# A change to a kernel

A Trainium2 kernel in raw Bass. Each change is traced through the code before it is run; then its result is given, and at the end why.

## The inputs

The reference program's inputs, by name, type and shape:

~~~text
x: float32 [8, 1024, 1024]
ctx_512: float32 [8, 64, 256]
L0_xattn_Wq: float32 [1024, 1024]
L0_xattn_Wkv_expand: float32 [2048, 256]
L0_xattn_Wout: float32 [1024, 1024]
L0_ffn_weight: bfloat16 [1024, 1024]
~~~

## The kernel

This version passes the check below. Parts that the changes do not touch are left out, as marked.

~~~python
from contextlib import ExitStack
import concourse.bass as bass
from concourse import mybir
F32 = mybir.dt.float32
F16 = mybir.dt.float16
BF16 = mybir.dt.bfloat16
U32 = mybir.dt.uint32
ALU = mybir.AluOpType
ACT = mybir.ActivationFunctionType
AX = mybir.AxisListType
ROWS_MAX = bass.bass_isa.ReduceOp.max
P = 128
HD = 64
LN_EPS = 1e-5
E4M3_MAX = 448.0
AMAX_TO = 2.0 ** 13
M_SCALE = 2.0 ** -20
# ... lines 18 to 23 stand in the diff
ROUND_LEAST = 1.5 * 2.0 ** 14
EXPONENT_BITS = 0x7F800000
HALF_BIT = 0x00400000
MASKED = -3.0e38
def xattn_ffn_kernel(nc, x, ctx, Wq, Wkv, Wout, Wffn, out):
    B, S, H = x.shape
    SK, L = ctx.shape[1:]
    NH = H // HD
    NP = NH // 2
    CT = H // P
    LT = L // P
    TB = S // P
    T = B * TB
    KEYS = B * SK
    HALF = 512
    assert SK == HD and NP == CT and KEYS == HALF and TB == 8
    x_rows = x.rearrange("b s h -> (b s) h")
    out_rows = out.rearrange("b s h -> (b s) h")
    with ExitStack() as scope:
        def sb(name, shape, dt):
            return scope.enter_context(nc.sbuf_tensor(name, shape, dt))
        def sem(name):
            return scope.enter_context(nc.semaphore(name))
        x1_dram = nc.dram_tensor("x1_scratch", [T * P, H], F32, kind="Internal").ap()
        kv_dram = nc.dram_tensor("kv_scratch", [2, P, 2 * NP, KEYS], F16, kind="Internal").ap()
        wq_stack = sb("wq_stack", [P, NH, H], F16)
        wo_t = sb("wo_t", [P, 2, NP, H], F16)
        m_buf = sb("m_buf", [P, 2, CT, H], F16)
        n_buf = sb("n_buf", [P, 2, NP, H], F16)
        k_hilo = sb("k_hilo", [P, NH, SK], F16)
        k_lohi = sb("k_lohi", [P, NH, SK], F16)
        v_diag = sb("v_diag", [P, 2, NP, P], F16)
        w8_raw = sb("w8_raw", [P, CT, H], BF16)
        tile_space = sb("tile_space", [P, 13, H], F32)
        xa = [tile_space[:, i, :] for i in (0, 1)]
        xr = [tile_space[:, i, :] for i in (2, 3)]
# ... lines 60 to 70 left out
        xt_buf = [halves(i) for i in (5, 8)]
# ... lines 72 to 78 left out
        amax4 = sb("amax4", [P, 4], F32)
        wout_sums = sb("wout_sums", [P, CT], F32)
        amax4_all = sb("amax4_all", [P, 4], F32)
        to_f16 = sb("to_f16", [P, 4], F32)
        from_f16 = sb("from_f16", [P, 4], F32)
        score_scale = sb("score_scale", [P, 1], F32)
        out_scale = sb("out_scale", [P, 1], F32)
        small = sb("small", [P, 16], F32)
# ... lines 87 to 95 left out
        hmax = sb("hmax", [P, NH], F32)
# ... lines 97 to 107 left out
        ps_s = scope.enter_context(nc.psum_tensor("ps_s", [P, H], F32))
        ps_o = scope.enter_context(nc.psum_tensor("ps_o", [P, H], F32))
        ps_x = scope.enter_context(nc.psum_tensor("ps_x", [P, H], F32))
        ps_p = scope.enter_context(nc.psum_tensor("ps_p", [P, H], F32))
        def flat(t):
            return t[:].rearrange("p a b c -> p (a b c)")
        wq_f = flat(m_buf).bitcast(F32).rearrange("p (j c) -> p j c", c=H)
# ... lines 115 to 130 stand in the diff
            return wq_stack[:].rearrange("p (j e) c -> p e j c", e=2)[:, e]
        const_made = sem("const_made")
        diag_zeroed = sem("diag_zeroed")
        got_ctx = sem("got_ctx")
        got_wkv = [sem(f"got_wkv{q}") for q in range(4)]
        got_wq = [sem(f"got_wq{i}") for i in range(4)]
# ... lines 137 to 142 stand in the diff
        wout_sum = sem("wout_sum")
        amax_rows = sem("amax_rows")
# ... lines 145 to 155 stand in the diff
        got_k = sem("got_k")
        got_v = sem("got_v")
        got_xa = [sem("got_xa0"), sem("got_xa1")]
        got_xr = [sem("got_xr0"), sem("got_xr1")]
# ... lines 160 to 164 left out
        x_turned = sem("x_turned")
# ... lines 166 to 168 left out
        grow_full = [sem("grow_full0"), sem("grow_full1")]
        grow_hi = [sem("grow_hi0"), sem("grow_hi1")]
        grow_free = [sem("grow_free0"), sem("grow_free1")]
        s_full = sem("s_full")
        s_read = sem("s_read")
# ... lines 174 to 224 left out
        x2 = [tile_space[:, i, :] for i in range(X2)]
        flat_n = flat(n_buf)
        v_t, u_t, g_t, a_t = ([flat_n[:, i * 2048:(i + 1) * 2048].bitcast(F32) for i in (k, k + 1)] for k in (0, 2, 4, 6))
        r_t = [tile_space[:, 10, :].bitcast(BF16)[:, i * H:(i + 1) * H] for i in (0, 1)]
        rt_t = [tile_space[:, 11, :].bitcast(BF16)[:, i * H:(i + 1) * H] for i in (0, 1)]
# ... lines 230 to 237 stand in the diff
        grow_ps = [ps_p, ps_x]
        AMAX_AT = {(0, 5): (0, 1), (0, 7): (2, 3), (1, 5): (4, 5), (1, 7): (6, 7)}
        QUANT_AT = {(3 + a // 2, 2 + a % 2 * 2): a for a in range(CT)}
        def uses(b, grown, c):
            return b * CT + grown * QUAD + c // 2
        PASSES = ((0, 0), (0, 1), (1, 0))
# ... lines 244 to 256 left out
        def _(sp):
            sp.dma_start(ctx_f, ctx.rearrange("b k l -> (b k) l").rearrange("(a p) l -> p a l", p=P)).then_inc(got_ctx, 16)
# ... lines 259 to 261 left out
            def load_wkv(q):
                sp.dma_start(wkv_f[:, 4 * q:4 * q + 4, :], wkv_rows[:, 4 * q:4 * q + 4, :]).then_inc(got_wkv[q], 16)
            load_wkv(0)
            load_wkv(1)
            for i in range(4):
                quarter = slice(2 * i, 2 * i + 2)
# ... lines 268 to 273 stand in the diff
            def load_x(to, got, t, e):
                sp.dma_start(to[e], x_rows[bass.ds(t * P, P), :]).then_inc(got[e], 16)
            def load_k(of):
                for to, swap in ((k_hilo, 0), (k_lohi, 1)):
                    for s, rows in enumerate((EVEN, ODD)):
                        for e in range(2):
                            sp.dma_start(to[rows].rearrange("d (j e) k -> d e j k", e=2)[:, e],
                                         of(s ^ swap, e)).then_inc(got_k, 16)
            def load_v(of):
                for s in range(2):
                    for rows in (EVEN, ODD):
# ... lines 285 to 322 stand in the diff
            def next_k(b):
                sp.wait_ge(grow_full[1], uses(b - 1, 0, CT - 1) + 1)
                if isinstance(b, int):
                    sp.wait_ge(kv_stored, 64)
                load_k(lambda s, e: kv_dram[s, (EVEN, ODD)[e], 0:NP, bass.ds(b * SK, SK)])
            def next_v(b):
                sp.wait_ge(grow_full[1], uses(b - 1, 1, CT - 1) + 1)
                load_v(lambda s, rows: kv_dram[s, rows, NP:NG, bass.ds(b * SK, SK)])
            def step(b, tt, e, t):
                known = isinstance(t, int)
# ... lines 333 to 377 left out
        def _(pool):
# ... lines 379 to 383 left out
                                    pattern=[[-1, P]], channel_multiplier=1).then_inc(const_made, 1)
            nc.gpsimd.affine_select(out=causal[:], in_=causal[:], compare_op=ALU.is_ge, fill=MASKED, base=0,
                                    pattern=[[-1, SK]], channel_multiplier=1).then_inc(const_made, 1)
# ... lines 387 to 401 stand in the diff
            pool.wait_ge(var1_ready, 1)
            nc.gpsimd.tensor_tensor(rstd1[:, old], var1[:, old], minus_half[:, old], ALU.pow).then_inc(rstd1_ready, 1)
            pool.wait_ge(var1_ready, 2)
            nc.gpsimd.tensor_tensor(rstd1[:, new], var1[:, new], minus_half[:, new], ALU.pow).then_inc(rstd1_ready, 1)
            with pool.Fori(0, T // X2) as q:
                for i in range(X2):
                    pool.wait_ge(y_ready, q * X2 + i + 1)
                    nc.gpsimd.tensor_tensor(x2[i], x2[i], y_t[i % 2], ALU.add).then_inc(sum_ready, 1)
        @block.tensor
        def _(pe):
            use = [0]
# ... lines 413 to 421 stand in the diff
            for lt in range(LT):
                for a in range(KEYS // P):
                    mm = nc.tensor.transpose(to[:, (lt * 4 + a) * P:(lt * 4 + a + 1) * P],
                                             ctx_f[:, a, lt * P:(lt + 1) * P], ident[:])
            mm.then_inc(turned, 1)
            def turn_wkv(q):
                pe.wait_ge(got_wkv[q], 16)
                to = next_slot()
                for lt in range(LT):
                    for a in range(4):
                        mm = nc.tensor.transpose(to[:, (lt * 4 + a) * P:(lt * 4 + a + 1) * P],
                                                 wkv_f[:, 4 * q + a, lt * P:(lt + 1) * P], ident[:])
                mm.then_inc(turned, 1)
            def expand(g2):
                to = next_slot()
                for half in range(2):
                    g = 2 * g2 + half
                    for lt in range(LT):
                        mm = nc.tensor.matmul(to[:, half * HALF:(half + 1) * HALF],
# ... lines 441 to 456 stand in the diff
                    nc.tensor.matmul(cols, w, k_hilo[:, h, :], start=True, stop=False)
                    mm = nc.tensor.matmul(cols, w, k_lohi[:, h, :], start=False, stop=True)
                mm.then_inc(grow_full[ct % 2], 1)
            def make_n(j, n):
                to = grow_ps[j % 2]
                pe.wait_ge(grow_free[j % 2], n)
                for i, (vs, ws) in enumerate(PASSES):
                    for half in range(2):
                        cols = slice(half * HALF, (half + 1) * HALF)
# ... lines 466 to 489 left out
            def step(b, tt, e, t):
                known = isinstance(t, int)
                last = known and t >= T - TB
                n_here = is_step(tt, 0)
                if n_here:
                    pe.wait_ge(got_v, 64 * b + 64)
                if not known or t + 1 < T:
                    m_last = is_step(tt, TB - 1)
                    pe.wait_ge(x_turned, 16 * t + 32)
# ... lines 499 to 504 stand in the diff
                            pe.wait_ge(grow_free[c % 2], uses(b + 1, 0, c) + 1)
                    between(0)
                    split_product(ps_s, xt_buf[1 - e], m_buf, s_full, between, m_chunk)
                if last and tt >= 1:
                    turn_w8(tt - 1)
                if b == 2 and is_step(tt, 5):
                    pe.wait_ge(w_amax_rows, 1)
                    nc.tensor.transpose(ps_x[:, 0:P], w_spread, ident[:]).then_inc(w_amax_turned, 1)
# ... lines 513 to 519 stand in the diff
                        pe.wait_ge(w8_ready, 2 * (b - 2))
                    def next_m(c):
                        make_m(c - 1, uses(b + 1, 0, c - 1))
                    split_product(ps_o, pt_buf[e], n_buf, o_full, next_m)
                elif known and t == T - 1:
                    for half in range(2):
                        cols = slice(half * HALF, (half + 1) * HALF)
                        for c in range(CT):
                            for i, (ls, rs) in enumerate(PASSES):
                                mm = nc.tensor.matmul(ps_o[:, cols], pt_buf[e][:, ls, c * P:(c + 1) * P],
                                                      n_buf[:, rs, c, cols], start=(c == 0 and i == 0),
                                                      stop=(c == CT - 1 and i == len(PASSES) - 1))
                        mm.then_inc((o_half, o_full)[half], 1)
                else:
                    def n_chunk(c):
                        if n_here:
                            pe.wait_ge(grow_free[c % 2], uses(b, 1, c) + 1)
                    split_product(ps_o, pt_buf[e], n_buf, o_full, ready=n_chunk)
# ... lines 538 to 565 stand in the diff
            def turn_r(t, e, first):
                pe.wait_ge(r_ready, t + 1)
                if not first:
# ... lines 569 to 596 left out
            linear(T - 2, 0, False)
            linear(T - 1, 1, False)
        @block.scalar
# ... lines 600 to 606 stand in the diff
                nc.scalar.activation(wq_nat_hi[:, pairs, :], wq_f[:, pairs, :], ACT.Copy,
# ... lines 608 to 641 stand in the diff
                                     scale=N_SCALE).then_inc(grow_hi[c % 2], 1)
            def take_m(c, n):
                act.wait_ge(grow_full[c % 2], n + 1)
                nc.scalar.activation(m_buf[:, 0, c, :], grow_ps[c % 2][:], ACT.Copy,
                                     scale=M_SCALE).then_inc(grow_hi[c % 2], 1)
            def x_high(t, e):
                act.wait_ge(xn_ready, t + 1)
                if not is_step(t, 0):
                    act.wait_ge(x_turned, 16 * t)
                nc.scalar.activation(x_rows2[:, 0, :], xn[e], ACT.Copy, scale=XN_SCALE).then_inc(x_hi, 1)
            def p_high(t):
                act.wait_ge(p_ready, t + 1)
                if not is_step(t, 0):
                    act.wait_ge(p_turned, 16 * t)
                nc.scalar.activation(p_rows2[:, 0, :], pr, ACT.Copy, scale=P_SCALE).then_inc(p_hi, 1)
            def exponentials(t):
                act.wait_ge(s_read, t + 1)
                nc.scalar.activation(ex, sub, ACT.Exp, scale=score_scale[:]).then_inc(exp_done, 1)
# ... lines 660 to 668 left out
            def w_magnitudes(a, t):
                act.wait_ge(w_value, a + 1)
                act.wait_ge(p_lo, t + 2)
                nc.scalar.activation(sub, ps_p[:], ACT.Abs, scale=ROUND_UNDER).then_inc(w_magnitude, 1)
            def copy_w8(a):
                act.wait_ge(w8_full, a + 1)
                nc.scalar.activation(w8_t[:, :, a * P:(a + 1) * P], w8_ps[a % 2].rearrange("p (c o) -> p c o", c=CT),
                                     ACT.Copy).then_inc(w8_read, 1)
            def step(b, tt, e, t):
# ... lines 678 to 686 stand in the diff
                    deviations(t - 1, 1 - e)
                if is_step(tt, 0):
                    for c in range(2, 4):
                        grow_n(c)
                piece = QUANT_AT.get((b, tt))
# ... lines 692 to 707 left out
                if not known or t + 1 < T:
                    p_high(t + 1)
                if piece is not None:
                    w_magnitudes(piece, t)
                if grow:
                    for c in range(2, CT):
# ... lines 714 to 733 stand in the diff
            def values(t, i, e, first):
                act.wait_ge(got_x1[i], (t - i) * (16 // X2) + 16)
                if not first:
                    act.wait_ge(g_done, t - 1)
                nc.scalar.activation(u_t[e], x2[i], ACT.Identity, bias=quant_b20[:, bass.ds(t, 1)],
                                     scale=quant_a20[:, bass.ds(t, 1)]).then_inc(u_ready, 1)
# ... lines 740 to 775 left out
        def _(dve):
            steps = [0]
            def then(ins):
# ... lines 779 to 824 stand in the diff
                                               in1=n_buf[:, 0, c, :], op0=ALU.mult,
                                               op1=ALU.subtract).then_inc(grow_free[c % 2], 1)
            def take_m(c, n):
                dve.wait_ge(grow_hi[c % 2], n + 1)
                nc.vector.scalar_tensor_tensor(out=m_buf[:, 1, c, :], in0=grow_ps[c % 2][:], scalar=M_SCALE,
                                               in1=m_buf[:, 0, c, :], op0=ALU.mult,
                                               op1=ALU.subtract).then_inc(grow_free[c % 2], 1)
            def x_low(t, e):
                dve.wait_ge(x_hi, t + 1)
                nc.vector.scalar_tensor_tensor(out=x_rows2[:, 1, :], in0=xn[e], scalar=XN_SCALE, in1=x_rows2[:, 0, :],
                                               op0=ALU.mult, op1=ALU.subtract).then_inc(x_lo, 1)
            def p_low(t):
                dve.wait_ge(p_hi, t + 1)
                nc.vector.scalar_tensor_tensor(out=p_rows2[:, 1, :], in0=pr, scalar=P_SCALE, in1=p_rows2[:, 0, :],
                                               op0=ALU.mult, op1=ALU.subtract).then_inc(p_lo, 1)
            def variance(t, e):
                dve.wait_ge(got_xa[e], (t - e) * 8 + 16)
                for half in range(2):
                    nc.vector.bn_stats(stats_a[:, half, :], xa[e][:, half * HALF:(half + 1) * HALF]).then_inc(a_stats, 1)
                dve.wait_ge(a_stats, 2 * t + 2)
                nc.vector.memset(wait_carrier[:], 0.0)
                nc.vector.bn_aggr(mv_a[e][:], stats_a[:].rearrange("p a b -> p (a b)")).then_inc(a_aggr, 1)
                dve.wait_ge(a_aggr, t + 1)
                nc.vector.tensor_scalar(veps[e][:], mv_a[e][:, 1:2], LN_EPS, None, ALU.add).then_inc(var_ready, 1)
            def normalise(t, e):
                dve.wait_ge(rstd_ready, t + 1)
                nc.vector.tensor_scalar(xn[e], xa[e], mv_a[e][:, 0:1], rstd[e][:], ALU.subtract,
                                        ALU.mult).then_inc(xn_ready, 1)
# ... lines 853 to 856 left out
            def mask_scores(t):
                dve.wait_ge(s_full, t + 1)
                nc.vector.tensor_tensor(heads(ps_s[:]), heads(ps_s[:]),
                                        causal[:].unsqueeze(1).to_broadcast([P, NH, SK]), ALU.add).then_inc(masked, 1)
            def maxima(t, masks=None):
                if masks is None:
                    dve.wait_ge(s_full, t + 1)
                else:
                    dve.wait_ge(masked, masks)
                nc.vector.tensor_reduce(hmax[:], heads(ps_s[:]), AX.X, ALU.max).then_inc(max_done, 1)
                dve.wait_ge(max_done, t + 1)
                nc.vector.tensor_tensor(heads(sub), heads(ps_s[:]), across(hmax[:]), ALU.subtract).then_inc(s_read, 1)
            def sums(t):
                dve.wait_ge(exp_done, t + 1)
                nc.vector.tensor_reduce(hsum[:], heads(ex), AX.X, ALU.add).then_inc(sum_done, 1)
            def probabilities(t):
                dve.wait_ge(sum_done, t + 1)
                nc.vector.reciprocal(hinv[:], hsum[:]).then_inc(inv_done, 1)
                dve.wait_ge(inv_done, t + 1)
                nc.vector.tensor_tensor(heads(pr), heads(ex), across(hinv[:]), ALU.mult).then_inc(p_ready, 1)
# ... lines 877 to 897 left out
            def w_values(a):
# ... lines 899 to 902 left out
                nc.vector.scalar_tensor_tensor(out=ps_p[:], in0=sub, scalar=SPLIT16, in1=ps_x[:], op0=ALU.mult,
                                               op1=ALU.subtract).then_inc(w_value, 1)
            def w_rounded(a):
                dve.wait_ge(w_magnitude, a + 1)
                then(nc.vector.scalar_tensor_tensor(out=ps_x[:], in0=sub, scalar=ROUND_LEAST, in1=ps_p[:],
                                                    op0=ALU.max, op1=ALU.add))
                nc.vector.scalar_tensor_tensor(out=w8_raw[:, a, :], in0=sub, scalar=ROUND_LEAST, in1=ps_x[:],
                                               op0=ALU.max, op1=ALU.subtract).then_inc(w8_ready, 1)
            def step(b, tt, e, t):
                known = isinstance(t, int)
# ... lines 913 to 918 stand in the diff
                    residual(t - 1, 1 - e, stored=not (known and t < 3))
                if here:
                    grow_n(0)
                if not (known and t == 0):
# ... lines 923 to 968 left out
                if (b, tt) == (2, 0):
                    dve.wait_ge(w_amax_part, CT)
                    then(nc.vector.tensor_reduce(small[:, 0:1], w_amax[:], AX.X, ALU.max))
                    nc.vector.tensor_copy(w_spread, small[:, 0:1].to_broadcast([P, P])).then_inc(w_amax_rows, 1)
                if (b, tt) == (2, 5):
# ... lines 974 to 976 left out
                    nc.vector.reciprocal(small[:, 5:6], small[:, 4:5]).then_inc(w_scale_made, 1)
                if last:
                    if tt == 1:
                        dve.wait_ge(kept, 2 * (T - TB))
# ... lines 981 to 1015 stand in the diff
            dve.wait_ge(got_xr[1], (T - 2) * 8 + 16)
            dve.wait_ge(x1_stored[1], (T - 2) * 8)
            for half in range(2):
                cols = slice(half * HALF, (half + 1) * HALF)
                dve.wait_ge((o_half, o_full)[half], (1, T)[half])
                nc.vector.scalar_tensor_tensor(out=x1[1][:, cols], in0=ps_o[:, cols], scalar=out_scale[:],
                                               in1=xr[1][:, cols], op0=ALU.mult,
                                               op1=ALU.add).then_inc((end_step, x1_ready)[half], 1)
# ... lines 1024 to 1127 left out
~~~

## The check

Each version is built for the chip and then run in the instruction-level simulator with its race detector on. The run must end, and the outputs must be finite and agree with the reference within bounds. A version can fail by a data race, a semaphore race, a deadlock, NaN or inf, wrong values, a read of memory that it has not written, or a refusal by the build. The simulator fills memory that was never written with NaN and refuses most reads of bytes that still belong to an earlier tile. The race detector takes semaphore waits and drains, with what follows from them, as order. Queue order serves between TensorE's matmuls and transposes, except in the row-tile case below; on another engine it does not order a compute instruction's write after an earlier compute instruction's read, whatever the distance. It also counts as data races, when nothing orders them, two engines on one PSUM bank and 32-partition quadrant, reads included; two matmuls from different row tiles of one tiling mode into one bank and quadrant; and two Pool instructions in which different Q7 cores both read or both write the same 16 partitions, the cores being counted from each operand's start partition. A wait on an engine's compute instruction covers its earlier compute instructions. Most reads of SBUF or PSUM bytes last written under another tensor's name are refused, padding included.

## Change 1, to the kernel above

~~~diff
--- before.py
+++ after.py
@@ -18,6 +18,7 @@
 N_SCALE = 2.0 ** -14
 XN_SCALE = 2.0 ** 10
 P_SCALE = 2.0 ** 14
+KV_TO = 2.0 ** 14
 AMAX_FLOOR = 2.0 ** -40
 ROUND_SHIFT = 2.0 ** 20
 ROUND_UNDER = 2.0 ** 20 - 4.0
@@ -115,16 +116,17 @@
         wout_f = flat(n_buf).bitcast(F32).rearrange("p (a c) -> p a c", c=H)
         wkv_f = tile_space[:, 8:12, :].rearrange("p a (b l) -> p (a b) l", l=L)
         ctx_f = tile_space[:, 12, :].rearrange("p (a l) -> p a l", l=L)
-        wkv_t = tile_space[:, 4:8, :].rearrange("p (a q) r -> p a (q r)", a=LT)
         ctx_t = tile_space[:, 3, :].rearrange("p (a k) -> p a k", a=LT)
-        k_f = wo_t[:, 1].rearrange("p j c -> p (j c)").bitcast(F32).rearrange("p (j k) -> p j k", k=KEYS)
-        v_f = w8_raw[:].rearrange("p j c -> p (j c)").bitcast(F32).rearrange("p (j k) -> p j k", k=KEYS)
-        k_hi_t, k_lo_t = (tile_space[:, i:i + 2, :].rearrange("p a c -> p (a c)").bitcast(F16)
-                          .rearrange("p (j k) -> p j k", k=KEYS) for i in (8, 10))
-        v_hi_t, v_lo_t = (flat(n_buf)[:, i:i + 4096].rearrange("p (j k) -> p j k", k=KEYS) for i in (0, 4096))
+        wkv_t = (wq_stack[:].rearrange("p h c -> p (h c)")[:, NH * H // 2:].bitcast(F32)
+                 .rearrange("p (a q) -> p a q", a=LT))
+        w8_flat = w8_raw[:].rearrange("p j c -> p (j c)").bitcast(F16)
+        k_hi_t, k_lo_t = (w8_flat[:, i:i + 4096].rearrange("p (j k) -> p j k", k=KEYS) for i in (0, 4096))
+        v_hi_t, v_lo_t = (tile_space[:, i:i + 2, :].rearrange("p a c -> p (a c)").bitcast(F16)
+                          .rearrange("p (j k) -> p j k", k=KEYS) for i in (6, 10))
+        k_diag = v_diag
+        unread = tile_space[:, 12, :]
         wq_nat_hi = wo_t[:, 0]
-        wq_nat_lo = [tile_space[:, i, :].bitcast(F16).rearrange("p (j c) -> p j c", c=H)
-                     for i in (12, 0, 1, 2)]
+        wq_nat_lo = wo_t[:, 1]
         NG = 2 * NP
         EVEN, ODD = slice(0, HD), slice(HD, P)
         def wq_heads(e):
@@ -137,6 +139,10 @@
         got_wout = [sem(f"got_wout{i}") for i in range(2)]
         turned = sem("turned")
         turned_read = sem("turned_read")
+        kv_read = sem("kv_read")
+        bound_rows = sem("bound_rows")
+        bound_done = sem("bound_done")
+        diag_filled = sem("diag_filled")
         wt_full = sem("wt_full")
         wt_hi = sem("wt_hi")
         wt_free = sem("wt_free")
@@ -145,11 +151,8 @@
         amax_done = sem("amax_done")
         scales_made = sem("scales_made")
         dve_step = sem("dve_step")
-        k_hi = sem("k_hi")
-        v_hi = sem("v_hi")
+        kv_hi = sem("kv_hi")
         wq_hi = sem("wq_hi")
-        k_split = sem("k_split")
-        v_split = sem("v_split")
         wq_split = sem("wq_split")
         wq_moved = [sem(f"wq_moved{i}") for i in range(4)]
         kv_stored = sem("kv_stored")
@@ -230,8 +233,9 @@
         y_t = [tile_space[:, 12, :].bitcast(BF16)[:, i * H:(i + 1) * H] for i in (0, 1)]
         r_ps = [ps_x[:, 0:HALF].bitcast(BF16), ps_p[:, 0:HALF].bitcast(BF16)]
         y_ps = [ps_s, ps_o]
-        slots0 = [ps_s, ps_o, ps_x, ps_p]
-        USES0 = 13
+        SLOTS0 = [(ps_s, ps_o, ps_x, ps_p)["soxp".index(k)] for k in "soxpsoxpsxoso"]
+        EARLIER0 = [max((m for m in range(n) if "soxpsoxpsxoso"[m] == "soxpsoxpsxoso"[n]), default=None) for n in range(13)]
+        KV_USES = (3, 4, 5, 6, 9, 10, 11, 12)
         def is_step(tt, n):
             return isinstance(tt, int) and tt == n
         QUAD = CT // 2
@@ -268,6 +272,8 @@
                 sp.dma_start(wq_f[:, quarter, :], wq_rows[:, quarter, :]).then_inc(got_wq[i], 16)
             load_wkv(2)
             load_wkv(3)
+            for e in range(2):
+                sp.dma_start(xa[e], x_rows[e * P:(e + 1) * P, :]).then_inc(got_xa[e], 16)
             for i in range(2):
                 half = slice(4 * i, 4 * i + 4)
                 sp.dma_start(wout_f[:, half, :], wout_rows[:, half, :]).then_inc(got_wout[i], 16)
@@ -285,38 +291,35 @@
                         sp.dma_start(v_diag[rows, s, :, rows], of(s, rows)).then_inc(got_v, 16)
             def move_wq(i):
                 pairs = slice(2 * i, 2 * i + 2)
-                for src, even_to, odd_to in ((wq_nat_hi[:, pairs, :], EVEN, ODD), (wq_nat_lo[i], ODD, EVEN)):
+                for src, even_to, odd_to in ((wq_nat_hi[:, pairs, :], EVEN, ODD), (wq_nat_lo[:, pairs, :], ODD, EVEN)):
                     sp.dma_start(wq_heads(0)[even_to, pairs, :], src[EVEN]).then_inc(wq_moved[i], 16)
                     sp.dma_start(wq_heads(1)[odd_to, pairs, :], src[ODD]).then_inc(wq_moved[i], 16)
-            for i in range(4):
-                sp.wait_ge(wq_split, i + 1)
-                move_wq(i)
-            sp.wait_ge(k_split, 1)
-            load_k(lambda s, e: (k_hi_t, k_lo_t)[s][(EVEN, ODD)[e], :, 0:SK])
             def turn_x(t, e):
                 sp.dma_start_transpose(xt_blocks[e], x_rows2.rearrange("p s n -> p (s n)")).then_inc(x_turned, 16)
             def turn_p(t, e):
                 sp.dma_start_transpose(pt_blocks[e], p_rows2.rearrange("p s n -> p (s n)")).then_inc(p_turned, 16)
-            sp.wait_ge(wq_moved[1], 64)
-            load_x(xa, got_xa, 0, 0)
-            sp.wait_ge(wq_moved[2], 64)
-            load_x(xa, got_xa, 1, 1)
-            sp.wait_ge(wq_moved[3], 64)
-            load_x(xr, got_xr, 0, 0)
-            for s, src in enumerate((k_hi_t, k_lo_t)):
-                sp.dma_start(kv_dram[s, :, 0:NP, :], src).then_inc(kv_stored, 16)
+            for i in range(2):
+                sp.wait_ge(wq_split, i + 1)
+                move_wq(i)
             sp.wait_ge(x_lo, 1)
             turn_x(0, 0)
             load_x(xa, got_xa, 2, 0)
-            sp.wait_ge(kv_stored, 32)
+            load_x(xr, got_xr, 0, 0)
+            sp.wait_ge(wq_split, 4)
+            sp.wait_ge(turned, 13)
+            move_wq(2)
+            move_wq(3)
             sp.wait_ge(x_lo, 2)
             turn_x(1, 1)
             load_x(xa, got_xa, 3, 1)
-            sp.wait_ge(diag_zeroed, 1)
-            sp.wait_ge(v_split, 1)
+            for k in range(2):
+                sp.wait_ge(grow_full[k], QUAD)
+            sp.wait_ge(kv_read, 8)
             load_v(lambda s, rows: (v_hi_t, v_lo_t)[s][rows, :, 0:SK])
-            for s, src in enumerate((v_hi_t, v_lo_t)):
-                sp.dma_start(kv_dram[s, :, NP:NG, :], src).then_inc(kv_stored, 16)
+            for first, pair in ((NP, (v_hi_t, v_lo_t)), (0, (k_hi_t, k_lo_t))):
+                for s, src in enumerate(pair):
+                    sp.dma_start(kv_dram[s, :, first:first + NP, :], src).then_inc(kv_stored, 16)
+            sp.wait_ge(kv_stored, 64)
             sp.wait_ge(p_lo, 1)
             turn_p(0, 0)
             sp.dma_start(w8_raw[:], Wffn.rearrange("(a p) c -> p a c", p=P)).then_inc(got_w8, 16)
@@ -387,15 +390,29 @@
             pool.wait_ge(const_made, 5)
             nc.gpsimd.tensor_copy(ident_bf[:], ident[:]).then_inc(const_made, 1)
             nc.gpsimd.memset(flat(v_diag), 0.0).then_inc(diag_zeroed, 1)
-            for i in range(2):
-                pool.wait_ge(amax_rows, i + 1)
-                nc.gpsimd.partition_all_reduce(amax4_all[:, i:i + 1], amax4[:, i:i + 1], P, ROWS_MAX).then_inc(amax_done, 1)
+            pool.wait_ge(bound_rows, 1)
+            nc.gpsimd.partition_all_reduce(small[:, 10:12], small[:, 8:10], P, ROWS_MAX).then_inc(bound_done, 1)
+            pool.wait_ge(amax_rows, 1)
+            nc.gpsimd.partition_all_reduce(amax4_all[:, 0:1], amax4[:, 0:1], P, ROWS_MAX).then_inc(amax_done, 1)
+            pool.wait_ge(bound_rows, 2)
+            nc.gpsimd.partition_all_reduce(small[:, 13:14], small[:, 12:13], P, ROWS_MAX).then_inc(bound_done, 1)
+            pool.wait_ge(bound_done, 2)
+            pool.wait_ge(kv_read, 4)
+            pool.wait_ge(diag_zeroed, 1)
+            for s, src in enumerate((k_hi_t, k_lo_t)):
+                for i, rows in enumerate((EVEN, ODD)):
+                    if s + i > 0:
+                        pool.wait_ge(diag_filled, 2 * s + i)
+                    nc.gpsimd.tensor_copy(k_diag[rows, s, :, rows], src[rows, :, 0:SK]).then_inc(diag_filled, 1)
+            pool.wait_ge(diag_filled, 4)
             def inverse_deviation(t, e):
                 pool.wait_ge(var_ready, t + 1)
                 nc.gpsimd.tensor_tensor(rstd[e][:], veps[e][:], minus_half[:, 0:1], ALU.pow).then_inc(rstd_ready, 1)
-            pool.wait_ge(amax_rows, 3)
-            nc.gpsimd.partition_all_reduce(amax4_all[:, 2:4], amax4[:, 2:4], P, ROWS_MAX).then_inc(amax_done, 1)
-            with pool.Fori(0, T // 2) as j:
+            for t in range(2):
+                inverse_deviation(t, t)
+            pool.wait_ge(amax_rows, 2)
+            nc.gpsimd.partition_all_reduce(amax4_all[:, 2:3], amax4[:, 2:3], P, ROWS_MAX).then_inc(amax_done, 1)
+            with pool.Fori(1, T // 2) as j:
                 inverse_deviation(2 * j, 0)
                 inverse_deviation(2 * j + 1, 1)
             old, new = slice(0, T - TB), slice(T - TB, T)
@@ -413,9 +430,12 @@
             def next_slot():
                 n = use[0]
                 use[0] += 1
-                if n >= 4:
-                    pe.wait_ge(turned_read, n - 3)
-                return slots0[n % 4]
+                before = EARLIER0[n]
+                if before in KV_USES:
+                    pe.wait_ge(kv_read, KV_USES.index(before) + 1)
+                elif before is not None:
+                    pe.wait_ge(turned_read, sum(k not in KV_USES for k in range(before + 1)))
+                return SLOTS0[n]
             pe.wait_ge(const_made, 6)
             pe.wait_ge(got_ctx, 16)
             to = next_slot()
@@ -441,16 +461,29 @@
                                               wkv_t[:, lt, g * P:(g + 1) * P], ctx_t[:, lt, :],
                                               start=(lt == 0), stop=(lt == LT - 1))
                 mm.then_inc(turned, 1)
-            for i in range(2):
-                turn_wkv(2 * i)
-                turn_wkv(2 * i + 1)
-                pe.wait_ge(turned_read, use[0])
-                for g2 in range(4 * i, 4 * i + 4):
-                    expand(g2)
+            turn_wkv(0)
+            turn_wkv(1)
+            pe.wait_ge(turned_read, 3)
+            for g2 in range(4):
+                expand(g2)
+            turn_wkv(2)
+            turn_wkv(3)
+            pe.wait_ge(turned_read, 5)
+            for g2 in range(4, 6):
+                expand(g2)
+            def first_m(ct):
+                to = grow_ps[ct % 2]
+                if ct >= 2:
+                    pe.wait_ge(grow_free[ct % 2], ct // 2)
+                for j in range(NP):
+                    cols = to[:, j * P:(j + 1) * P]
+                    for i, (ws, ks) in enumerate(PASSES):
+                        mm = nc.tensor.matmul(cols, (wq_nat_hi, wq_nat_lo)[ws][:, j, ct * P:(ct + 1) * P],
+                                              k_diag[:, ks, j, :], start=(i == 0), stop=(i == len(PASSES) - 1))
+                mm.then_inc(grow_full[ct % 2], 1)
             def make_m(ct, n):
                 to = grow_ps[ct % 2]
-                if not is_step(n, 0):
-                    pe.wait_ge(grow_free[ct % 2], n)
+                pe.wait_ge(grow_free[ct % 2], n)
                 for h in range(NH):
                     cols = to[:, h * SK:(h + 1) * SK]
                     w = wq_stack[:, h, ct * P:(ct + 1) * P]
@@ -499,6 +532,8 @@
                     pe.wait_ge(s_read, t + 1)
                     def between(c):
                         if n_here and c < CT:
+                            if b == 0:
+                                pe.wait_ge(wt_free, c + 1 if c % 2 == 0 else CT)
                             make_n(c, uses(b, 1, c))
                     def m_chunk(c):
                         if m_last:
@@ -513,7 +548,10 @@
                 pe.wait_ge(p_turned, 16 * t + 16)
                 pe.wait_ge(x1_ready, t + 1)
                 if is_step(tt, TB - 2) and not last:
-                    pe.wait_ge(got_k, 128 * b + 256)
+                    pe.wait_ge(got_k, 128 * b + 128)
+                    if b == 0:
+                        for i in range(4):
+                            pe.wait_ge(wq_moved[i], 64)
                     if b == 2:
                         pe.wait_ge(w_scale_made, 1)
                     if b >= 3:
@@ -538,28 +576,29 @@
             def turn_wout(j):
                 if j >= 2:
                     pe.wait_ge(wt_free, j - 1)
-                to = (ps_s, ps_o)[j % 2]
+                to = (ps_o, ps_x)[j % 2]
                 for a in range(CT):
                     mm = nc.tensor.transpose(to[:, a * P:(a + 1) * P], wout_f[:, a, j * P:(j + 1) * P], ident[:])
                 mm.then_inc(wt_full, 1)
-            pe.wait_ge(turned_read, USES0)
+            pe.wait_ge(diag_filled, 4)
+            pe.wait_ge(wq_split, 4)
+            pe.wait_ge(turned_read, 5)
+            pe.wait_ge(kv_read, 5)
+            for c in range(CT):
+                first_m(c)
+                if c < 2:
+                    expand(6 + c)
             for i in range(2):
                 pe.wait_ge(got_wout[i], 16)
-            turn_wout(0)
-            pe.wait_ge(got_k, 128)
-            for i in range(4):
-                pe.wait_ge(wq_moved[i], 64)
-            for c in range(CT):
-                make_m(c, c // 2)
+            pe.wait_ge(x_turned, 16)
+            pe.wait_ge(kv_read, 8)
+            def first_chunk(c):
+                pe.wait_ge(grow_free[c % 2], c // 2 + 1)
+            def weave_wout(c):
                 if c == 1:
-                    pe.wait_ge(wout_sum, CT)
-                if c >= 1:
-                    turn_wout(c)
-            pe.wait_ge(wt_free, NP - 1)
-            for k in range(2):
-                pe.wait_ge(grow_free[k], QUAD)
-            pe.wait_ge(x_turned, 16)
-            split_product(ps_s, xt_buf[0], m_buf, s_full)
+                    pe.wait_ge(grow_free[1], QUAD)
+                turn_wout(c - 1)
+            split_product(ps_s, xt_buf[0], m_buf, s_full, weave_wout, first_chunk)
             for b in range(B):
                 batch(pe, b, step, unroll=(b == B - 1))
             turn_w8(CT - 1)
@@ -600,7 +639,7 @@
         def _(act):
             def copy_out(n, to):
                 act.wait_ge(turned, n + 1)
-                nc.scalar.activation(to, slots0[n % 4][:].rearrange("p (a k) -> p a k", a=2),
+                nc.scalar.activation(to, SLOTS0[n][:].rearrange("p (a k) -> p a k", a=2),
                                      ACT.Copy).then_inc(turned_read, 1)
             def split_wq_hi(i):
                 pairs = slice(2 * i, 2 * i + 2)
@@ -608,34 +647,34 @@
                                      scale=to_f16[:, 0:1]).then_inc(wq_hi, 1)
             def copy_wkv(n, q):
                 copy_out(n, wkv_t[:, :, q * HALF:(q + 1) * HALF])
-            def copy_kv(n, to, g2):
-                copy_out(n, to[:, 2 * g2:2 * g2 + 2, :])
+            def split_kv_hi(n, to, g2, col):
+                act.wait_ge(turned, n + 1)
+                nc.scalar.activation(to[:, 2 * g2:2 * g2 + 2, :], SLOTS0[n][:].rearrange("p (a k) -> p a k", a=2),
+                                     ACT.Copy, scale=to_f16[:, col:col + 1]).then_inc(kv_hi, 1)
+            def sum_wout(a):
+                act.wait_ge(got_wout[a // 4], 16)
+                if a > 0:
+                    act.wait_ge(wout_sum, a)
+                nc.scalar.activation(unread, wout_f[:, a, :], ACT.Abs,
+                                     accum_out=wout_sums[:, a:a + 1]).then_inc(wout_sum, 1)
             copy_out(0, ctx_t)
             copy_wkv(1, 0)
             copy_wkv(2, 1)
-            for g2 in range(4):
-                if g2 == 3:
-                    act.wait_ge(scales_made, 1)
-                    split_wq_hi(0)
-                copy_kv(3 + g2, k_f, g2)
+            act.wait_ge(scales_made, 1)
+            for g2 in range(3):
+                split_kv_hi(3 + g2, k_hi_t, g2, 1)
+            act.wait_ge(scales_made, 2)
+            split_wq_hi(0)
+            split_kv_hi(6, k_hi_t, 3, 1)
             copy_wkv(7, 2)
             copy_wkv(8, 3)
             for i in range(1, 4):
                 split_wq_hi(i)
-            act.wait_ge(scales_made, 2)
-            for i in range(2):
-                part = slice(4 * i, 4 * i + 4)
-                nc.scalar.activation(k_hi_t[:, part, :], k_f[:, part, :], ACT.Copy, scale=to_f16[:, 1:2]).then_inc(k_hi, 1)
-            for g2 in range(4):
-                copy_kv(9 + g2, v_f, g2)
-            act.wait_ge(turned_read, USES0)
-            for a in range(CT):
-                if a % 4 == 0:
-                    act.wait_ge(got_wout[a // 4], 16)
-                if a > 0:
-                    act.wait_ge(wout_sum, a)
-                nc.scalar.activation(ps_o[:], wout_f[:, a, :], ACT.Abs,
-                                     accum_out=wout_sums[:, a:a + 1]).then_inc(wout_sum, 1)
+            act.wait_ge(scales_made, 3)
+            split_kv_hi(9, v_hi_t, 0, 3)
+            split_kv_hi(10, v_hi_t, 1, 3)
+            for a in range(2):
+                sum_wout(a)
             def take_n(c, n):
                 act.wait_ge(grow_full[c % 2], n + 1)
                 nc.scalar.activation(n_buf[:, 0, c, :], grow_ps[c % 2][:], ACT.Copy,
@@ -678,9 +717,10 @@
                 known = isinstance(t, int)
                 last = known and t >= T - TB
                 grow_n = lambda c: take_n(c, uses(b, 1, c))
+                if known and t == 0:
+                    first_step()
+                    return
                 if is_step(tt, 0):
-                    if known and t == 0:
-                        act.wait_ge(kv_stored, 64)
                     for c in range(2):
                         grow_n(c)
                 if not (known and t == 0):
@@ -714,20 +754,37 @@
                         grow_m(c)
             def take_wout(j):
                 act.wait_ge(wt_full, j + 1)
-                nc.scalar.activation(wo_t[:, 0, j, :], (ps_s, ps_o)[j % 2][:], ACT.Copy,
+                if j % 2 == 0:
+                    act.wait_ge(wq_moved[j // 2], 64)
+                nc.scalar.activation(wo_t[:, 0, j, :], (ps_o, ps_x)[j % 2][:], ACT.Copy,
                                      scale=to_f16[:, 2:3]).then_inc(wt_hi, 1)
-            act.wait_ge(scales_made, 3)
+            x_high(0, 0)
             for c in range(CT):
                 take_m(c, c // 2)
-                if c % 2 == 0:
-                    act.wait_ge(wq_moved[c // 2], 64)
-                take_wout(c)
-                if c == 4:
-                    x_high(0, 0)
-            x_high(1, 1)
-            nc.scalar.activation(v_hi_t, v_f, ACT.Copy, scale=to_f16[:, 3:4]).then_inc(v_hi, 1)
-            exponentials(0)
-            p_high(0)
+                if c in (1, 2):
+                    split_kv_hi(10 + c, v_hi_t, 1 + c, 3)
+                if c == 3:
+                    x_high(1, 1)
+                if c < CT - 2:
+                    sum_wout(2 + c)
+            act.wait_ge(scales_made, 4)
+            for j in range(CT):
+                take_wout(j)
+            def first_step():
+                grow_n = lambda c: take_n(c, uses(0, 1, c))
+                grow_n(0)
+                grow_n(1)
+                exponentials(0)
+                grow_n(2)
+                grow_n(3)
+                p_high(0)
+                for c in range(4, 6):
+                    grow_n(c)
+                x_high(2, 0)
+                for c in range(6, CT):
+                    grow_n(c)
+                exponentials(1)
+                p_high(1)
             for b in range(B):
                 batch(act, b, step, unroll=True)
             copy_w8(CT - 1)
@@ -779,46 +836,63 @@
                 steps[0] += 1
                 ins.then_inc(dve_step, 1)
                 dve.wait_ge(dve_step, steps[0])
-            def powers(cols, n):
-                dve.wait_ge(amax_done, n)
+            def powers(cols, n, to=AMAX_TO):
                 then(nc.vector.tensor_scalar(amax4_all[:, cols], amax4_all[:, cols], AMAX_FLOOR, None, ALU.max))
                 then(nc.vector.tensor_scalar(amax4_all[:, cols].bitcast(U32), amax4_all[:, cols].bitcast(U32),
                                              EXPONENT_BITS, None, ALU.bitwise_and))
-                then(nc.vector.tensor_scalar(from_f16[:, cols], amax4_all[:, cols], 1.0 / AMAX_TO, None, ALU.mult))
+                then(nc.vector.tensor_scalar(from_f16[:, cols], amax4_all[:, cols], 1.0 / to, None, ALU.mult))
                 nc.vector.reciprocal(to_f16[:, cols], from_f16[:, cols]).then_inc(scales_made, 1)
                 dve.wait_ge(scales_made, n)
-            for i in range(4):
+            def wkv_sums(q):
+                dve.wait_ge(got_wkv[q], 16)
+                then(nc.vector.tensor_reduce(hmax[:, 4 * q:4 * q + 4], wkv_f[:, 4 * q:4 * q + 4, :], AX.X, ALU.add,
+                                             apply_absolute_value=True))
+            def wq_peak(i):
                 dve.wait_ge(got_wq[i], 16)
-                nc.vector.tensor_reduce(small[:, 4 + i:5 + i], wq_f[:, 2 * i:2 * i + 2, :], AX.XY, ALU.max,
-                                        apply_absolute_value=True).then_inc(dve_step, 1)
-            steps[0] = 4
-            dve.wait_ge(dve_step, steps[0])
-            nc.vector.tensor_reduce(amax4[:, 0:1], small[:, 4:8], AX.X, ALU.max).then_inc(amax_rows, 1)
-            powers(slice(0, 1), 1)
+                then(nc.vector.tensor_reduce(small[:, 4 + i:5 + i], wq_f[:, 2 * i:2 * i + 2, :], AX.XY, ALU.max,
+                                             apply_absolute_value=True))
             def split_wq_lo(i):
                 pairs = slice(2 * i, 2 * i + 2)
                 dve.wait_ge(wq_hi, i + 1)
-                nc.vector.scalar_tensor_tensor(out=wq_nat_lo[i], in0=wq_f[:, pairs, :], scalar=to_f16[:, 0:1],
+                nc.vector.scalar_tensor_tensor(out=wq_nat_lo[:, pairs, :], in0=wq_f[:, pairs, :], scalar=to_f16[:, 0:1],
                                                in1=wq_nat_hi[:, pairs, :], op0=ALU.mult,
                                                op1=ALU.subtract).then_inc(wq_split, 1)
+            def split_kv_lo(n, to, hi, g2, col):
+                dve.wait_ge(kv_hi, KV_USES.index(n) + 1)
+                part = slice(2 * g2, 2 * g2 + 2)
+                nc.vector.scalar_tensor_tensor(out=to[:, part, :], in0=SLOTS0[n][:].rearrange("p (a k) -> p a k", a=2),
+                                               scalar=to_f16[:, col:col + 1], in1=hi[:, part, :], op0=ALU.mult,
+                                               op1=ALU.subtract).then_inc(kv_read, 1)
+            dve.wait_ge(got_ctx, 16)
+            then(nc.vector.tensor_reduce(small[:, 8:9], ctx_f, AX.XY, ALU.max, apply_absolute_value=True))
+            wkv_sums(0)
+            wkv_sums(1)
+            nc.vector.tensor_reduce(small[:, 9:10], hmax[:, 0:8], AX.X, ALU.max).then_inc(bound_rows, 1)
+            wq_peak(0)
+            dve.wait_ge(bound_done, 1)
+            then(nc.vector.tensor_tensor(amax4_all[:, 1:2], small[:, 10:11], small[:, 11:12], ALU.mult))
+            powers(slice(1, 2), 1, KV_TO)
+            wq_peak(1)
+            split_kv_lo(3, k_lo_t, k_hi_t, 0, 1)
+            wq_peak(2)
+            wq_peak(3)
+            nc.vector.tensor_reduce(amax4[:, 0:1], small[:, 4:8], AX.X, ALU.max).then_inc(amax_rows, 1)
+            split_kv_lo(4, k_lo_t, k_hi_t, 1, 1)
+            dve.wait_ge(amax_done, 1)
+            powers(slice(0, 1), 2)
+            split_kv_lo(5, k_lo_t, k_hi_t, 2, 1)
+            wkv_sums(2)
+            wkv_sums(3)
+            nc.vector.tensor_reduce(small[:, 12:13], hmax[:, 8:16], AX.X, ALU.max).then_inc(bound_rows, 1)
             split_wq_lo(0)
-            dve.wait_ge(turned_read, 7)
-            nc.vector.tensor_reduce(amax4[:, 1:2], k_f, AX.XY, ALU.max, apply_absolute_value=True).then_inc(amax_rows, 1)
-            split_wq_lo(1)
-            powers(slice(1, 2), 2)
+            split_kv_lo(6, k_lo_t, k_hi_t, 3, 1)
+            dve.wait_ge(bound_done, 2)
+            then(nc.vector.tensor_tensor(amax4_all[:, 3:4], small[:, 10:11], small[:, 13:14], ALU.mult))
+            powers(slice(3, 4), 3, KV_TO)
+            for i in range(1, 4):
+                split_wq_lo(i)
             then(nc.vector.tensor_scalar(score_scale[:], from_f16[:, 0:1], from_f16[:, 1:2],
                                          1.0 / (M_SCALE * XN_SCALE * HD ** 0.5), ALU.mult, ALU.mult))
-            split_wq_lo(2)
-            split_wq_lo(3)
-            for i in range(2):
-                part = slice(4 * i, 4 * i + 4)
-                dve.wait_ge(k_hi, i + 1)
-                lo = nc.vector.scalar_tensor_tensor(out=k_lo_t[:, part, :], in0=k_f[:, part, :], scalar=to_f16[:, 1:2],
-                                                    in1=k_hi_t[:, part, :], op0=ALU.mult, op1=ALU.subtract)
-                lo.then_inc((dve_step, k_split)[i], 1)
-            steps[0] += 1
-            dve.wait_ge(turned_read, USES0)
-            then(nc.vector.tensor_reduce(amax4[:, 3:4], v_f, AX.XY, ALU.max, apply_absolute_value=True))
             def take_n(c, n):
                 dve.wait_ge(grow_hi[c % 2], n + 1)
                 nc.vector.scalar_tensor_tensor(out=n_buf[:, 1, c, :], in0=grow_ps[c % 2][:], scalar=N_SCALE,
@@ -913,6 +987,9 @@
                 last = known and t >= T - TB
                 ahead = not known or t + 2 < T
                 here = is_step(tt, 0)
+                if known and t == 0:
+                    first_step()
+                    return
                 grow_n = lambda c: take_n(c, uses(b, 1, c))
                 grow_m = lambda c: take_m(c, uses(b + 1, 0, c))
                 if not (known and t == 0):
@@ -981,35 +1058,55 @@
                         nc.vector.tensor_copy(small[:, 15:16], mv_b[:, 0:1]).then_inc(var1_ready, 1)
             def take_wout(j):
                 dve.wait_ge(wt_hi, j + 1)
-                nc.vector.scalar_tensor_tensor(out=wo_t[:, 1, j, :], in0=(ps_s, ps_o)[j % 2][:], scalar=to_f16[:, 2:3],
+                nc.vector.scalar_tensor_tensor(out=wo_t[:, 1, j, :], in0=(ps_o, ps_x)[j % 2][:], scalar=to_f16[:, 2:3],
                                                in1=wo_t[:, 0, j, :], op0=ALU.mult, op1=ALU.subtract).then_inc(wt_free, 1)
+            variance(0, 0)
+            split_kv_lo(9, v_lo_t, v_hi_t, 0, 3)
+            normalise(0, 0)
+            split_kv_lo(10, v_lo_t, v_hi_t, 1, 3)
+            x_low(0, 0)
+            for c in range(CT):
+                take_m(c, c // 2)
+                if c in (1, 2):
+                    split_kv_lo(10 + c, v_lo_t, v_hi_t, 1 + c, 3)
+                if c == 0:
+                    variance(1, 1)
+                if c == 2:
+                    normalise(1, 1)
+                if c == 4:
+                    x_low(1, 1)
             dve.wait_ge(wout_sum, CT)
             nc.vector.tensor_reduce(amax4[:, 2:3], wout_sums[:], AX.X, ALU.add).then_inc(amax_rows, 1)
-            powers(slice(2, 4), 3)
+            dve.wait_ge(amax_done, 2)
+            powers(slice(2, 3), 4)
             then(nc.vector.tensor_scalar(out_scale[:], from_f16[:, 2:3], from_f16[:, 3:4],
                                          1.0 / (N_SCALE * P_SCALE), ALU.mult, ALU.mult))
-            for c in range(CT):
-                take_m(c, c // 2)
-                take_wout(c)
-                if c == 2:
-                    variance(0, 0)
-                if c == 3:
-                    normalise(0, 0)
-                if c == 5:
-                    x_low(0, 0)
-            variance(1, 1)
-            normalise(1, 1)
-            x_low(1, 1)
-            dve.wait_ge(v_hi, 1)
-            nc.vector.scalar_tensor_tensor(out=v_lo_t, in0=v_f, scalar=to_f16[:, 3:4], in1=v_hi_t, op0=ALU.mult,
-                                           op1=ALU.subtract).then_inc(v_split, 1)
-            dve.wait_ge(kv_stored, 32)
-            mask_scores(0)
-            maxima(0, masks=1)
-            sums(0)
-            probabilities(0)
-            p_low(0)
+            for j in range(CT):
+                take_wout(j)
+            def first_step():
+                grow_n = lambda c: take_n(c, uses(0, 1, c))
+                mask_scores(0)
+                grow_n(0)
+                maxima(0, masks=1)
+                grow_n(1)
+                sums(0)
+                grow_n(2)
+                probabilities(0)
+                grow_n(3)
+                p_low(0)
+                grow_n(4)
+                variance(2, 0)
+                grow_n(5)
+                normalise(2, 0)
+                grow_n(6)
+                x_low(2, 0)
+                grow_n(7)
+                maxima(1)
+                sums(1)
+                probabilities(1)
+                p_low(1)
             nc.vector.memset(wait_carrier[:], 0.0).then_inc(x1_ready, 1)
+            dve.wait_ge(kv_stored, 64)
             for b in range(B):
                 batch(dve, b, step, unroll=True)
             edge = small[:, 8:12]
~~~

### Trace

1. The diff, hunk by hunk.
- Constants: `KV_TO` = 2^14.
- Views: `wkv_t` moves to the second half of `wq_stack`; K splits go to `w8_raw`, V splits to tile_space 6-7 and 10-11; `k_diag` is `v_diag`; `unread` is slot 12; `wq_nat_lo` is `wo_t[:, 1]`.
- Semaphores: `kv_read`, `bound_rows`, `bound_done`, `diag_filled` and `kv_hi` are new; the k/v split ones go.
- PSUM slot table: `SLOTS0`, `EARLIER0`, `KV_USES` replace the ring of four.
- SP: early `xa` loads, `load_k` gone from the start, new order of `move_wq`, `turn_x`, `load_v` and the stores.
- Pool: bound reductions, four copies into `k_diag`, `inverse_deviation` for t = 0, 1 peeled.
- PE: `first_m`, new `expand` order, `turn_wout` on ps_o/ps_x woven into the first scores, `wt_free` waits in `between`, `got_k` 128 lower.
- ACT: splits straight from PSUM, `sum_wout` into `unread`, a `first_step`.
- DVE: bounds, splits from PSUM, new order, a `first_step` with `grow_n` interleaved.

2. Sizes. wkv_f holds 16 blocks of L in 4096 floats, so L = 256 and LT = 2. The second half of `wq_stack` is 8192 F16 = 4096 F32 = [2, 2048], which fits. `move_wq(2)` and `move_wq(3)` write heads 8 to 15, exactly those bytes; `sp.wait_ge(turned, 13)` puts them after the last expand. `move_wq(0)` and `(1)` write heads 0 to 7. `k_hi_t`/`k_lo_t` are 4096 elements each out of 8192. Each is a view of one named tensor, so no name is crossed.

3. PSUM slots. The string is s o x p s o x p s x o s o for n = 0..12. n=7 (p) follows 3: `kv_read` 1. n=8 (s) follows 4: 2. n=9 (x) follows 6: 4. n=10 (o) follows 5: 3. n=11 (s) follows 8: `turned_read` 5. n=12 (o) follows 10: `kv_read` 6. n=4, 5, 6 follow 0, 1, 2: `turned_read` 1, 2, 3. The non-KV uses are 0, 1, 2, 7, 8, five in all, so the counts match. Before `first_m`, `turned_read` 5 covers ps_p (n=7) and `kv_read` 5 covers ps_x (n=9). Before the first scores and ps_o, `kv_read` 8 covers n=11 and 12.

4. Does a hi/lo read pair collide in a bank? `split_kv_lo` waits `kv_hi` at index+1, and ACT issues 3, 4, 5, 6, 9, 10, 11, 12 in that order. Pairs are ordered.

5. `first_m`. Output columns j*128..+128 are contracted over the 128 partitions of pair j with the block-diagonal K. Each j is a closed group before the next starts, so `start` clearing the bank's bits (the Trainium skill's PSUM page: bits are cleared, not data) harms nothing. `load_v` overwrites `v_diag` only after `grow_full[k]` reaches QUAD = 4 on both, which is the eighth `first_m`. This closes.

6. `wo_t` reuse: `take_wout(j)` waits `wt_full` (PE past all `first_m`) and `wq_moved[j // 2]` 64. DVE follows by `wt_hi`. `wq_f` under `m_buf`: PE waits `wq_split` 4 before any `first_m`, so `take_m` is after every read of it.

7. Setup for a cycle. PE `expand(7)` waits `kv_read` 6, which is DVE's n=10 split after `normalise(0, 0)`; that needs Pool's `rstd_ready` 1, after `diag_filled` 4, after `kv_read` 4 and `bound_done` 2. DVE gives `kv_read` 4, and the `bound_rows` 1 and 2 behind `bound_done`, earlier. The fourth scale: `amax_rows` 2 comes after DVE's `variance(1, 1)`, so Pool's `inverse_deviation(1, 1)` is served. `weave_wout(1)` waits `grow_free[1]` 4, given by `take_m(7)`. `turn_wout(j)` waits `wt_free` j-1, and DVE's `take_wout` loop does not depend on s_full. Setup ends; `s_full` reaches 1.

8. First step, DVE. The order is `mask_scores(0)`, `grow_n(0)`, `maxima(0, masks=1)`. `mask_scores(0)` passes on `s_full` 1. `grow_n(0)` is `take_n(0, uses(0, 1, 0))` with uses = 0*8 + 1*4 + 0 = 4, so `dve.wait_ge(grow_hi[c % 2], n + 1)` waits `grow_hi[0]` >= 5. The four `take_m` on c = 0, 2, 4, 6 gave 4. The fifth is ACT's `take_n(0)`.

9. First step, ACT. After the `take_wout` loop, `first_step` starts with `grow_n(0)`, which waits `act.wait_ge(grow_full[c % 2], n + 1)`, `grow_full[0]` >= 5. `first_m` gave 4. The fifth comes only from `make_n(0, 4)`.

10. First step, PE. `make_n` is called from `between(c)` alone. In step t = 0 PE meets `pe.wait_ge(got_v, 64 * b + 64)`, then `pe.wait_ge(x_turned, 16 * t + 32)`, then `pe.wait_ge(s_read, t + 1)`, and only then the definition of `between` and the call `between(0)`. So `make_n(0)` is issued after `s_read` >= 1.
Could `s_read` reach 1 otherwise? Its increment is on the second `tensor_tensor` of `maxima`, and the first `maxima` on DVE stands after `grow_n(0)`. The lines around the PE wait are consecutive in the hunk, so no unseen line moves a `make_n` in front of it.

11. The circle: DVE `grow_n(0)` waits `grow_hi[0]` 5; ACT waits `grow_full[0]` 5; PE waits `s_read` 1; DVE gives that only after `grow_n(0)`. The engines' instruction streams run their waits in order, so none moves. In the code before, DVE ran `maxima(0)` through `p_low(0)` ahead of any `grow_n`, so `s_read` 1 did not depend on N.

12. Remaining places. `got_k` 128*b+128 fits eight DMAs per batch. `got_v` 64 fits four. Whether `sub`, `ex`, `p_rows2` or `x_rows2` share slots 6, 7, 10, 11 or 12 rests on left-out lines. The bound max|ctx| times the largest absolute row sum is above every |K|, and its scaled form stays under 2^15, inside F16 range.

13. Weighing. The setup counts are consistent. The circle in step 11 holds on every schedule, with no timing in it, and comes before any output. The possible slot overlaps cannot be shown from the printed lines. The forecast is a deadlock in the first step among DVE, ACT and PE.

Verdict before the run: it deadlocks (chance of passing: 4 in 100).

### Result

The version deadlocked.

~~~text
DeadlockException: Deadlock detected!
simulate(): machine quiescent with 26 timeline(s) still parked — deadlock:
  core 0 I-105: parked on SemWait { wait: SyncWait { sync_type: semaphore, id: 148, ant_name: Some("p_lo"), wait_mode: sem_ge_imm, wait_value: Some(1), wait_reg: None }, receive_overhead_ns: 0 }
  core 0 I-11094: parked on SemWait { wait: SyncWait { sync_type: semaphore, id: 152, ant_name: Some("grow_hi0"), wait_mode: sem_ge_imm, wait_value: Some(5), wait_reg: None }, receive_overhead_ns: 7 }
  core 0 I-1271: parked on SemWait { wait: SyncWait { sync_type: semaphore, id: 141, ant_name: Some("var_ready"), wait_mode: sem_ge_reg, wait_value: None, wait_reg: Some("Pool_tmp_1268") }, receive_overhead_ns: 35 }
[cut]
~~~

## Trying a fix

Step 11 of the trace names this circle. The message fits it: `grow_hi0` at 5 is DVE's first `grow_n(0)`, `p_lo` at 1 is SP before `turn_p(0, 0)`, and `var_ready` is Pool in its `Fori`. The rest is cut. `maxima(0, masks=1)` has to precede `grow_n(0)`.

~~~diff
--- before.py
+++ after.py
@@ -1087,6 +1087,6 @@
                 grow_n = lambda c: take_n(c, uses(0, 1, c))
                 mask_scores(0)
+                maxima(0, masks=1)
                 grow_n(0)
-                maxima(0, masks=1)
                 grow_n(1)
                 sums(0)
~~~

`s_read` 1 now does not depend on N, so PE reaches `make_n(0, 4)`, and the N chunks alternate with `exponentials(0)`, `p_high(0)` and `x_high(2, 0)` in matching order on ACT and DVE. No count changes. The risk is a second fault: `sub`, `ex` or `p_rows2` may lie on V's slots 6, 7, 10 or 11 before `kv_stored` 64. The printed placement of that wait suggests otherwise, so a pass is somewhat likelier than not. Chance of passing: 70 in 100.

The patched version passed the check.

The run confirms the forecast: the check passes with `maxima(0, masks=1)` ahead of `grow_n(0)`; the patched version was not run on a chip. The patch cures the fault by a real change of order and adds no wait. It gives up only the place of chunk 0 between mask and maxima. The try's "has to precede" holds only while PE keeps its order: moving `between(0)` ahead of PE's `s_read` wait would also open the circle by the printed lines, but was not run. The forecast's slot risk rested on left-out lines.

## Why change 1 failed

The rule comes from the code: each engine runs its own stream, and a wait holds everything after it. Before the change DVE ran `maxima(0, masks=1)` through `p_low(0)` ahead of any `grow_n`, so no wait on N stood before the first `s_read`. A chip would be harmed too: the Trainium skill's page on debugging hangs names an unsatisfiable set of semaphore waits as a usual cause.

The trace in hindsight. The trace's forecast of a deadlock was right, and steps 8 to 11 decided it. One detail of step 10 is false: `maxima` holds a `tensor_reduce` and a single `tensor_tensor`, and the `s_read` increment is on that one, not on a second `tensor_tensor`; the conclusion of the step is unaffected. The uses, the four `take_m` increments on even c, and the slot counts of step 3 recount as written. Step 7, on the setup ending, leaned on the left-out body of `split_product`. The failing run settles part of it, since DVE got past all setup and `mask_scores(0)`. That run stopped before it could settle the slot overlaps left open in step 12. The patched version's pass speaks against a fault from them in the simulator: the patch writes `sub` earlier, by moving `maxima`, but places no buffer elsewhere.

To carry over. When work is interleaved into an engine's stream, follow each new wait to its producer on the other engines and check that the producer is not issued behind a wait that this engine satisfies only after the new wait.
